# A change to a kernel

A Trainium2 kernel in raw Bass. Each change is traced through the code before it is run; then its result is given, and at the end why.

## The inputs

From the reference program:

~~~python
kernel_name = 'mk_decoder_preln_d1_seqx_r4_98bcc9'
~~~

The reference program's inputs, by name, type and shape:

~~~text
x: float32 [1, 2048, 256]
ctx_1024: float32 [1, 1601, 256]
L0_attn_Wq: float32 [256, 256]
L0_attn_Wk: float32 [256, 256]
L0_attn_Wv: float32 [256, 256]
L0_attn_Wo: float32 [256, 256]
L0_attn_Wg1: float32 [256, 16]
L0_attn_Wg2: float32 [16, 256]
L0_attn_norm_w: float32 [256]
L0_xattn_W_q: float32 [256, 256]
L0_xattn_b_q: float32 [256]
L0_xattn_W_k: float32 [256, 256]
L0_xattn_b_k: float32 [256]
L0_xattn_W_v: float32 [256, 256]
L0_xattn_b_v: float32 [256]
L0_xattn_W_o: float32 [256, 256]
L0_xattn_b_o: float32 [256]
L0_ffn_keys: float32 [16, 256]
L0_ffn_w1: float32 [16, 1024, 256]
L0_ffn_b1: float32 [16, 1024]
L0_ffn_w2: float32 [16, 256, 1024]
L0_ffn_b2: float32 [16, 256]
L0_ffn_rw: float32 [16, 256]
L0_ffn_rb: float32 [16]
~~~

## The kernel

This version passes the check below. Parts that the changes do not touch are left out, as marked.

~~~python
from contextlib import ExitStack
import numpy as np
import concourse.bass as bass
from concourse import mybir
ALU = mybir.AluOpType
ACT = mybir.ActivationFunctionType
F32 = mybir.dt.float32
BF16 = mybir.dt.bfloat16
U32 = mybir.dt.uint32
I32 = mybir.dt.int32
AX_X = mybir.AxisListType.X
P = 128
N = 2048
D = 256
KD = D // P
H = 16
HD = D // H
BLK = 512
NB = N // BLK
CH = 128
NC = BLK // CH
FT = 2 * D // P
HPT = H // FT
KEYS = 1601
KT = -(-KEYS // P)
KEYP = KT * P
KPART = KEYP // 4
EXP = 16
TOPK = 4
F = 1024
# ... lines 31 to 61 left out
def decoder_layer(nc, d):
    with ExitStack() as ctx:
        def sb(name, shape, dt=F32):
            return ctx.enter_context(nc.sbuf_tensor(name, shape, dt))
        def sem(name):
            return ctx.enter_context(nc.semaphore(name))
        psum = ctx.enter_context(nc.psum_tensor("psum", [P, 8, BLK], F32))
        x_t = sb("x_t", [P, KD, N])
        const = sb("const", [P, 6, P])
        mean_w, ident, causal = const[:, 0, :], const[:, 1, :], const[:, 2, :]
        own_state, expert_no, head_rows, half_rows = const[:, 3, 0:64], const[:, 3, 64:64 + EXP], const[:, 3, 96:96 + HPT], const[:, 4, 0:2]
        eps_ln = sb("eps_ln", [P, 1])
        eps_rms = sb("eps_rms", [P, 1])
        ones = sb("ones", [P, BLK])
        cent = sb("cent", [P, KD, BLK])
        sq = sb("sq", [P, KD, BLK])
        lnv = sb("lnv", [P, BLK])
        rstd = sb("rstd", [P, BLK])
        xn = sb("xn", [P, KD, BLK])
# ... lines 81 to 83 left out
        x_wo = sb("x_wo", [P, KD, D])
        x_wq = sb("x_wq", [P, KD, D])
        x_bq = sb("x_bq", [P, KD])
        x_bo = sb("x_bo", [P, KD])
# ... lines 88 to 94 left out
        n_dram = nc.dram_tensor("minus_ones", (P * BLK // 2,), BF16, kind="Internal").ap()
        k_dram = nc.dram_tensor("k_parts", (3, D, KEYP), BF16, kind="Internal").ap()
        Q_PART, K_PART = (0, 0, 1, 1, 0, 2), (0, 1, 0, 1, 2, 0)
        NPR = len(Q_PART)
        SHIFT = NPR * HD
        assert SHIFT == 96
        kps, kk_in, kp0, kr0, kp1, kp2, k_out, k_sqd, k_lps, k_lmax, k_neg, ld_wk = (sem("k_" + n) for n in (
            "kps", "kk_in", "kp0", "kr0", "kp1", "kp2", "out", "sqd", "lps", "lmax", "neg", "ld_wk"))
        a_sems = []
        with ExitStack() as st, nc.Block() as block:
# ... lines 105 to 148 left out
            s_mean = sema("mean"); s_cent = sema("cent"); s_sq = sema("sq"); s_var = sema("var")
            s_lnv = sema("lnv"); s_rstd = sema("rstd"); s_xn = sema("xn")
# ... lines 151 to 186 left out
            def _(pool):
# ... lines 188 to 191 left out
                def padded_values(i):
                    for u in range(2):
                        pool.wait_ge(s_vpl, 2 * i + u + 1)
                        src = v_pl[:, 2 * u:2 * u + 2, 0:D].rearrange("p c (h e d) -> p c h e d", e=2, d=HD)
# ... lines 196 to 223 left out
            def _(act):
# ... lines 225 to 289 left out
                def context_keys(i):
                    for t in range(KD):
# ... lines 292 to 294 left out
                        act.activation(kk[:, t, i * KPART:(i + 1) * KPART], psum[:, 5 + t, 0:KPART], ACT.Identity,
                                       bias=x_bk[:, t:t + 1]).then_inc(kk_in, 1)
# ... lines 297 to 336 left out
            def _(dve):
                def centred(b):
                    dve.wait_ge(s_mean, b + 1)
                    dve.tensor_tensor(cent[:], x_t[:, :, b * BLK:(b + 1) * BLK], psum[:, 3:4, :].to_broadcast([P, KD, BLK]),
                                      ALU.subtract).then_inc(s_cent, 1)
                def normalised(b):
                    dve.wait_ge(s_rstd, b + 1)
                    dve.wait_ge(s_cent, b + 1)
                    dve.tensor_tensor(xa[:, b % 2], cent[:], rstd[:].unsqueeze(1).to_broadcast([P, KD, BLK]), ALU.mult).then_inc(s_xn, 1)
# ... lines 346 to 495 left out
            def _(pe):
                def mean(b):
                    for k in range(KD):
                        mm = pe.matmul(psum[:, 3, :], mean_w, x_t[:, k, b * BLK:(b + 1) * BLK], start=k == 0, stop=k == KD - 1)
                    mm.then_inc(s_mean, 1)
                def variance(b):
                    pe.wait_ge(s_sq, b + 1)
                    for k in range(KD):
                        mm = pe.matmul(psum[:, 4, :], mean_w, sq[:, k, :], start=k == 0, stop=k == KD - 1)
                    mm.then_inc(s_var, 1)
# ... lines 506 to 673 left out
        k_op = arena[:].bitcast(BF16).rearrange("p (h n) -> p h n", h=H)
# ... lines 675 to 677 left out
        q_dram = nc.dram_tensor("q_parts", (3, D, N), BF16, kind="Internal").ap()
        m_dram = nc.dram_tensor("shifts", (NB, H, BLK), BF16, kind="Internal").ap()
        s_qop = [sem("b_qop_%d" % g) for g in range(4)]
# ... lines 681 to 685 left out
        def load_query_shifts(sp, i, g, landed):
            heads = slice(4 * g, 4 * g + 4)
            sp.dma_start(q_op[SHIFT:SHIFT + 1, heads], m_dram[bass.ds(i, 1), heads]).then_inc(landed, 16)
        MAX_BOUND = 40.0
        exact = sb("exact", [1, 1], I32)
        with ExitStack() as st, nc.Block() as block:
            def sbk(name, shape, dt=F32):
                return st.enter_context(nc.sbuf_tensor(name, shape, dt))
            x_bv = sbk("x_bv", [P, D])
# ... lines 695 to 701 stand in the diff
            b_all = sbk("b_all", [H, 1])
            b_low = sbk("b_low", [H, 1])
# ... lines 704 to 733 stand in the diff
            @block.scalar
            def _(act):
                def squares(b):
                    act.wait_ge(s_cent, b + 1)
                    if b > 0:
                        act.wait_ge(s_var, b)
                    act.activation(sq[:], cent[:], ACT.Square).then_inc(s_sq, 1)
# ... lines 741 to 747 left out
                def queries(b):
                    for t in range(KD):
# ... lines 750 to 752 left out
                        act.activation(qq[:, t, :], psum[:, 2 + t, :], ACT.Identity, bias=q_bias[:, t:t + 1],
                                       scale=float(HD) ** -0.5).then_inc(s_qq, 1)
                    act.wait_ge(s_qq, KD * b + KD)
                    if b > 0:
                        act.wait_ge(s_qlp, b)
                    act.activation(q_sq[:], qq[:], ACT.Square).then_inc(s_qsq, 1)
                def shifts(b):
                    act.wait_ge(s_btop, b + 1)
# ... lines 761 to 766 stand in the diff
                for b in range(NB):
# ... lines 768 to 775 left out
            def _(dve):
                def centred(b):
                    dve.wait_ge(s_mean, b + 1)
                    dve.tensor_tensor(cent[:], x_t[:, :, b * BLK:(b + 1) * BLK], psum[:, 0:1, :].to_broadcast([P, KD, BLK]),
                                      ALU.subtract).then_inc(s_cent, 1)
                def normalised(b):
                    dve.wait_ge(s_rstd, b + 1)
                    dve.wait_ge(s_cent, b + 1)
                    if b > 0:
                        dve.wait_ge(s_qps, KD * b)
# ... lines 786 to 802 stand in the diff
                    dve.wait_ge(s_qlen, b + 1)
                    dve.tensor_reduce(b_top[:, b:b + 1], q_len[:, b, :], AX_X, ALU.max).then_inc(s_btop, 1)
                def values(kt):
                    rows = min(P, KEYS - kt * P)
                    dve.wait_ge(vps, kt + 1)
                    for e in range(2):
                        dve.tensor_tensor(v_pad[0:rows, kt].rearrange("p (u e j) d -> p u e j d", u=2, e=2)[:, :, e, :, HD * e:HD * e + HD],
                                          psum[0:rows, 4 + kt % 2, 0:D].rearrange("p (u e j d) -> p u e j d", u=2, e=2, d=HD)[:, :, e],
# ... lines 811 to 843 left out
            def _(pe):
                def mean(b):
                    if b > 0:
                        pe.wait_ge(s_lnv, b)
                    for k in range(KD):
                        mm = pe.matmul(psum[:, 0, :], mean_w, x_t[:, k, b * BLK:(b + 1) * BLK], start=k == 0, stop=k == KD - 1)
                    mm.then_inc(s_mean, 1)
                def variance(b):
                    pe.wait_ge(s_sq, b + 1)
                    for k in range(KD):
                        mm = pe.matmul(psum[:, 0, :], mean_w, sq[:, k, :], start=k == 0, stop=k == KD - 1)
                    mm.then_inc(s_var, 1)
# ... lines 856 to 870 left out
                def values(kt):
                    rows = min(P, KEYS - kt * P)
# ... lines 873 to 881 left out
                for b in range(NB):
                    variance(b)
# ... lines 884 to 886 left out
                    if b + 1 < NB:
                        mean(b + 1)
                    lengths(b)
# ... lines 890 to 895 stand in the diff
            mx_t = st.enter_context(nc.sbuf_tensor("mx_t", [H, BLK], BF16))
            x_q, x_ms, x_mx, x_mt, x_mn, x_out = (sem("x_" + n) for n in ("q", "ms", "mx", "mt", "mn", "out"))
# ... lines 898 to 903 stand in the diff
                            sp.dma_start(q_all[r * HD:(r + 1) * HD], q_dram[n].rearrange("(h j) n -> j h n", j=HD)[:, :, bass.ds(i * BLK, BLK)]).then_inc(x_q, 16)
                        sp.wait_ge(x_mn, i + 1)
                        sp.dma_start(m_dram[bass.ds(i, 1)].rearrange("o h n -> (o h) n"), mx_t[:]).then_inc(x_out, 16)
# ... lines 907 to 918 left out
            def _(dve):
                with dve.If(dve.value_load(exact[0:1, 0:1], min_val=0, max_val=1)):
                    with dve.Fori(0, NB) as i:
                        turned = dve.to_reg(i)
# ... lines 923 to 961 left out
        with ExitStack() as st:
            def sbb(name, shape, dt=F32):
                return st.enter_context(nc.sbuf_tensor(name, shape, dt))
# ... lines 965 to 967 left out
            on = sbb("on", [P, KD, BLK])
            sums_row = [[HD] * 32, [0] * 32]
            GR = KT * 4
            s_sc, s_ex, s_pv, s_os, s_dn, s_rd, s_odd, s_on, s_wps, s_x2 = (sem("b_" + n) for n in (
                "sc", "ex", "pv", "os", "dn", "rd", "odd", "on", "wps", "x2"))
            rconst = sbb("rconst", [P, NC * EXP + EXP + TILES + TT + 1])
            seg = rconst[:, 0:NC * EXP]
            region = rconst[:, NC * EXP:NC * EXP + EXP]
            tile_no = rconst[:, NC * EXP + EXP:NC * EXP + EXP + TILES]
            tok_no = rconst[:, NC * EXP + EXP + TILES:]
# ... lines 978 to 989 stand in the diff
            lg = sbb("lg", [P, NC, EXP])
            top = sbb("top", [P, NC, 8])
            tix = sbb("tix", [P, NC, 8], U32)
            tif = sbb("tif", [P, NC, TOPK])
            wx = sbb("wx", [P, NC, TOPK])
            wsum = sbb("wsum", [P, NC])
            oh = sbb("oh", [P, NC, TOPK, EXP])
            pick = sbb("pick", [P, NC, TOPK, EXP])
            chosen = sbb("chosen", [P, EXP, NC])
            upto = sbb("upto", [P, EXP, NC])
            base = sbb("base", [P, EXP])
            pos = sbb("pos", [P, EXP, NC])
            slot = sbb("slot", [P, NC, TOPK])
            slot_i = sbb("slot_i", [P, NC, TOPK], I32)
            slot_t = sbb("slot_t", [P, NC, TOPK])
            entry = sbb("entry", [P, NC, TOPK, 2])
            need_i = sbb("need_i", [P, EXP], I32)
            need = sbb("need", [P, EXP])
            ends = sbb("ends", [P, EXP])
# ... lines 1009 to 1021 stand in the diff
            w1 = arena[:, 0:2 * W1].rearrange("p (a n) -> p a n", a=2)
# ... lines 1023 to 1029 left out
            idx = sbb("idx", [P, 8], U32)
            yb = sbb("yb", [P, D])
# ... lines 1032 to 1034 left out
            l_xg = [seme("ld_xg_%d" % n) for n in range(4)]
            s_idx = seme("idx"); s_xt = seme("xt"); s_xgt = seme("xgt"); s_hp = seme("hp"); s_hid = seme("hid"); s_yp = seme("yp")
# ... lines 1037 to 1050 stand in the diff
                with sp.Fori(0, NB - 1) as i:
                    for g in range(4):
                        sp.wait_ge(s_sc, 2 * GR * i + 2 * KT * (g + 1))
                        load_query_parts(sp, i + 1, g)
                        load_query_shifts(sp, i + 1, g, s_qop[g])
                def expert(t):
                    return sp.value_load(e_int[0:1, bass.ds(t, 1)], min_val=0, max_val=EXP - 1)
# ... lines 1058 to 1092 left out
                sp.dma_start(d["out"].rearrange("o n c -> (o n) c"), y_rows[0:N]).then_inc(out_done, 16)
                sp.wait_ge(out_done, 16)
# ... lines 1095 to 1121 stand in the diff
                                                    in_=entry[:, c, k, :], in_offset=None).then_inc(s_scat, 16)
                pool.wait_ge(s_zout, 32)
                pool.wait_ge(s_yout, 16 * NB)
                pool.wait_ge(s_xout, 16 * NB)
                def gather(t, a):
                    at = pool.value_load(place[0:1, bass.ds(t, 1)], min_val=0, max_val=2 * SPAN - 2)
                    pool.tensor_copy(idx[:, a:a + 1], slots[:, bass.ds(at, 1)].bitcast(U32)).then_inc(s_idx, 1)
# ... lines 1129 to 1133 left out
                def add(t, a):
# ... lines 1135 to 1144 left out
                with pool.Fori(0, TILES // 8) as i:
                    for a in range(8):
# ... lines 1147 to 1149 left out
                        add(t, a)
                for t in range(TILES // 8 * 8, TILES):
                    if t + G < TILES:
                        pool.wait_ge(s_xt, t + 1)
                        gather(t + G, (t + G) % 8)
# ... lines 1155 to 1165 stand in the diff
                def steps(i, first):
                    for n in range(GR):
                        for e in range(2):
# ... lines 1169 to 1171 left out
                            if step >= 3:
                                act.wait_ge(s_pv, step - 2)
# ... lines 1174 to 1187 stand in the diff
                        act.wait_ge(s_hp, 2 * t + b + 1)
                        for f in range(FF // 2 * b, FF // 2 * (b + 1)):
                            act.activation(hid[:, a, f, :], psum[:, 2 * a + b, (f % 4) * P:(f % 4 + 1) * P], ACT.Gelu,
                                           bias=w1[:, a, KD * F + f:KD * F + f + 1]).then_inc(s_hid, 1)
                act.preload_act_table_set("gelu_and_others")
                with act.Fori(0, TILES // 2) as i:
# ... lines 1194 to 1198 left out
            def _(dve):
# ... lines 1200 to 1202 left out
                def heads(i, g):
# ... lines 1204 to 1210 left out
                    if g % 2 == 0:
                        dve.scalar_tensor_tensor(out=on[:, g // 2, :], in0=osb[:, 0, :], scalar=half_rows[:, 0:1], in1=rden[:],
                                                 op0=ALU.mult, op1=ALU.mult).then_inc(s_on, 1)
                    else:
                        dve.scalar_tensor_tensor(out=rden[:], in0=osb[:, 1, :], scalar=half_rows[:, 1:2], in1=rden[:],
                                                 op0=ALU.mult, op1=ALU.mult).then_inc(s_odd, 1)
                        dve.wait_ge(s_odd, 2 * i + g // 2 + 1)
                        dve.wait_ge(s_on, 4 * i + g)
                        dve.tensor_tensor(on[:, g // 2, :], on[:, g // 2, :], rden[:], ALU.add).then_inc(s_on, 1)
# ... lines 1220 to 1252 stand in the diff
                    for c in range(NC):
                        dve.max(top[:, c, :], lg[:, c, :]).then_inc(s_top, 1)
                    ordered = dve.to_reg(2 * NC * j + NC)
                    dve.wait_ge(ld_const, 16)
                    dve.wait_ge(s_top, ordered)
                    for c in range(NC):
                        dve.max_index(tix[:, c, :], top[:, c, :], lg[:, c, :]).then_inc(s_top, 1)
                def choice(j):
                    dve.tensor_tensor(wx[:], top[:, :, 0:TOPK], top[:, :, 0:1].to_broadcast([P, NC, TOPK]), ALU.subtract).then_inc(s_gap, 1)
                    dve.wait_ge(s_top, 2 * NC * j + 2 * NC)
                    dve.tensor_copy(tif[:], tix[:, :, 0:TOPK]).then_inc(s_oh, 1)
                    dve.wait_ge(s_oh, 3 * j + 1)
                    dve.tensor_tensor(oh[:].rearrange("p t j e -> p (t j) e"),
                                      tif[:].rearrange("p t j -> p (t j)").unsqueeze(2).to_broadcast([P, NC * TOPK, EXP]),
                                      expert_no.unsqueeze(1).to_broadcast([P, NC * TOPK, EXP]), ALU.is_equal).then_inc(s_oh, 1)
                    dve.wait_ge(s_oh, 3 * j + 2)
                    dve.tensor_reduce(chosen[:], oh[:].rearrange("p t j e -> p e t j"), AX_X, ALU.add).then_inc(s_oh, 1)
                def entries(j):
                    dve.wait_ge(s_scat, 16 * NC * TOPK * j)
                    dve.tensor_copy(entry[:, :, :, 0:1].bitcast(U32),
                                    tok_no[:, bass.ds(j * NC, NC)].unsqueeze(2).unsqueeze(3).to_broadcast([P, NC, TOPK, 1])).then_inc(s_entry, 1)
                    dve.wait_ge(s_exp, j + 1)
                    dve.tensor_reduce(wsum[:], wx[:], AX_X, ALU.add).then_inc(s_wsum, 1)
                    dve.wait_ge(s_wsum, 2 * j + 1)
                    dve.reciprocal(wsum[:], wsum[:]).then_inc(s_wsum, 1)
                    dve.wait_ge(s_wsum, 2 * j + 2)
# ... lines 1279 to 1287 stand in the diff
                    dve.tensor_tensor(pos[:], pos[:], within, ALU.add).then_inc(s_within, 1)
                    dve.wait_ge(s_within, 5 * j + 3)
                    dve.tensor_tensor(pos[:], pos[:], base[:].unsqueeze(2).to_broadcast([P, EXP, NC]), ALU.add).then_inc(s_within, 1)
                    dve.wait_ge(s_within, 5 * j + 4)
                    dve.tensor_tensor(base[:], base[:], upto[:, :, NC - 1], ALU.add).then_inc(s_within, 1)
                    dve.tensor_tensor(pick[:], oh[:], pos[:].rearrange("p e t -> p t e").unsqueeze(2).to_broadcast([P, NC, TOPK, EXP]),
                                      ALU.mult).then_inc(s_slot, 1)
# ... lines 1295 to 1298 left out
                    dve.wait_ge(s_slot, 7 * j + 3)
                    dve.tensor_scalar(slot_i[:], slot_i[:], 7, None, ALU.arith_shift_right).then_inc(s_slot, 1)
                    dve.wait_ge(s_slot, 7 * j + 4)
                    dve.tensor_scalar(slot_t[:], slot_i[:], float(1 - P * SPAN), None, ALU.mult).then_inc(s_slot, 1)
                    dve.wait_ge(s_slot, 7 * j + 5)
                    dve.scalar_tensor_tensor(out=slot_t[:], in0=slot[:], scalar=float(SPAN), in1=slot_t[:], op0=ALU.mult, op1=ALU.add).then_inc(s_slot, 1)
                    dve.wait_ge(s_slot, 7 * j + 6)
# ... lines 1306 to 1326 stand in the diff
                    sums(i, 3)
                    heads(i, 3)
# ... lines 1329 to 1351 stand in the diff
                dve.wait_ge(s_within, 5 * NB)
                dve.tensor_tensor(need[:], base[:], region, ALU.subtract).then_inc(s_etile, 1)
                dve.wait_ge(s_etile, 1)
                dve.tensor_scalar(need[:], need[:], float(P - 1), None, ALU.add).then_inc(s_etile, 1)
                dve.wait_ge(s_etile, 2)
                dve.tensor_copy(need_i[:], need[:]).then_inc(s_etile, 1)
                dve.wait_ge(s_etile, 3)
# ... lines 1359 to 1411 left out
            def _(pe):
                def scores(i, n):
                    g, kt = divmod(n, KT)
                    rows = min(P, KEYS - kt * P)
# ... lines 1416 to 1428 left out
                def weighted(i, n):
                    g, kt = divmod(n, KT)
                    rows = min(P, KEYS - kt * P)
# ... lines 1432 to 1434 left out
                    for j in range(4):
                        mm = pe.matmul(psum[32 * j:32 * j + 32, 6, :], v_pad[0:rows, kt, 4 * g + j, :], pr[0:rows, (GR * i + n) % 3, j, :],
                                       start=kt == 0, stop=kt == KT - 1)
                    mm.then_inc(s_pv, 1)
                def output(i, t):
                    pe.wait_ge(s_on, 4 * i + 4)
                    if t > 0:
                        pe.wait_ge(s_x2, KD * i + t)
# ... lines 1443 to 1499 stand in the diff
                        g, kt = divmod(n, KT)
                        scores(i, n)
                        if n > 0:
                            weighted(i, n - 1)
                        elif not first:
                            weighted(i - 1, GR - 1)
                        if first and n == 5:
                            key_lengths()
                        if first:
                            continue
                        j = i - 1
                        if n == 6:
# ... lines 1512 to 1532 stand in the diff
                for i in range(1, NB):
                    steps(i, False)
# ... lines 1535 to 1546 stand in the diff
                    s, rnd = (t % G, t // G + 1) if s is None else (s, rnd)
                    pe.wait_ge(l_xg[s], 16 * rnd)
                    for k in range(KD):
                        mm = pe.transpose(psum[:, 6 + s % 2, k * P:(k + 1) * P], xg[:, s, k * P:(k + 1) * P], ident)
                    mm.then_inc(s_xt, 1)
                def first(t, a, rnd):
# ... lines 1553 to 1560 left out
                def second(t, a, rnd):
                    pe.wait_ge(l_w2[a], 16 * rnd + 16)
                    pe.wait_ge(s_hid, FF * (t + 1))
                    for f in range(FF):
                        mm = pe.matmul(psum[:, 4 + a, 0:D], hid[:, a, f, :], w2[:, a, f, :], start=f == 0, stop=f == FF - 1)
# ... lines 1566 to 1571 stand in the diff
                with pe.Fori(0, LAST // G) as i:
                    for a in range(G):
                        t = G * i + a
                        pe.wait_ge(s_hid, FF * t)
                        first(t + 1, (a + 1) % 2, 2 * i + 1 + (a + 1) // 2)
# ... lines 1577 to 1585 left out
def layouts(i):
    rope, const = constants()
    def rows(w):
# ... lines 1589 to 1625 left out
~~~

## The check

Each version is built for the chip and then run in the instruction-level simulator with its race detector on. The run must end, and the outputs must be finite and agree with the reference within bounds. A version can fail by a data race, a semaphore race, a deadlock, NaN or inf, wrong values, a read of memory that it has not written, or a refusal by the build. The simulator fills memory that was never written with NaN and refuses most reads of bytes that still belong to an earlier tile.

## Change 1, to the kernel above

~~~diff
--- before.py
+++ after.py
@@ -695,7 +695,7 @@
             q_bias = sbk("q_bias", [P, KD])
             qq = sbk("qq", [P, KD, BLK])
             q_sq = sbk("q_sq", [P, KD, BLK])
-            qp = sbk("qp", [P, 3, KD, BLK], BF16)
+            qp = sbk("qp", [P, 2, 3, KD, BLK], BF16)
             q_len = sbk("q_len", [H, NB, BLK])
             shift = sbk("shift", [H, NB, BLK], BF16)
             b_top = sbk("b_top", [H, NB])
@@ -704,30 +704,30 @@
             k_row, vps, v_in, v_set, ld_bv = (sem("k_" + n) for n in ("row", "vps", "v_in", "v_set", "ld_bv"))
             s_mean, s_cent, s_sq, s_var, s_lnv, s_rstd, s_xn = (sem("q_" + n) for n in ("mean", "cent", "sq", "var", "lnv", "rstd", "xn"))
             s_bias, s_qps, s_qq, s_qp0, s_qr0, s_qp1, s_qp2 = (sem("q_" + n) for n in ("bias", "qps", "qq", "qp0", "qr0", "qp1", "qp2"))
-            s_qsq, s_qlp, s_qlen, s_btop, s_lnb, s_shift, s_bmax, s_few, s_flag, s_qout, s_mout = (sem("q_" + n) for n in (
-                "qsq", "qlp", "qlen", "btop", "lnb", "shift", "bmax", "few", "flag", "qout", "mout"))
+            s_qsq, s_qlp, s_qlen, s_btop, s_lnb, s_shift, s_bmax, s_few, s_flag, s_mout = (sem("q_" + n) for n in (
+                "qsq", "qlp", "qlen", "btop", "lnb", "shift", "bmax", "few", "flag", "mout"))
+            s_qout = [sem("q_qout_%d" % n) for n in range(2)]
+            def load_key_parts(engine, r):
+                engine.dma_start(k_op[r * HD:(r + 1) * HD], k_dram[K_PART[r]].rearrange("(h j) n -> j h n", j=HD)[:, :, 0:KEYS]).then_inc(k_row, 16)
             @block.sync
             def _(sp):
                 sp.dma_start(x_bv[:], d["x_bv"].partition_broadcast(P)).then_inc(ld_bv, 16)
                 sp.wait_ge(k_out, 16 + 16 * 3 * NB)
-                for r, n in enumerate(K_PART):
-                    sp.dma_start(k_op[r * HD:(r + 1) * HD], k_dram[n].rearrange("(h j) n -> j h n", j=HD)[:, :, 0:KEYS]).then_inc(k_row, 16)
-                sp.dma_start(k_op[SHIFT:SHIFT + 1], n_dram[0:H * KEYS].rearrange("(o h n) -> o h n", o=1, h=H)).then_inc(k_row, 16)
+                for r in (0, 1, 2):
+                    load_key_parts(sp, r)
                 for b in range(NB):
                     sp.wait_ge(s_qp1, b + 1)
                     sp.wait_ge(s_qp2, b + 1)
                     for n in range(3):
-                        sp.dma_start(q_dram[n].rearrange("(t p) n -> p t n", p=P)[:, :, b * BLK:(b + 1) * BLK], qp[:, n]).then_inc(s_qout, 16)
+                        sp.dma_start(q_dram[n].rearrange("(t p) n -> p t n", p=P)[:, :, b * BLK:(b + 1) * BLK], qp[:, b % 2, n]).then_inc(s_qout[b % 2], 16)
                     sp.wait_ge(s_shift, b + 1)
                     sp.dma_start(m_dram[b], shift[:, b, :]).then_inc(s_mout, 16)
-                    if b == 2:
-                        sp.wait_ge(s_qout, 16 * 3 * 3)
-                        sp.wait_ge(s_mout, 16 * 3)
+                    if b == 1:
+                        sp.wait_ge(s_qout[0], 16 * 3)
+                        sp.wait_ge(s_mout, 16 * 2)
                         for g in range(4):
                             load_query_parts(sp, 0, g)
                             load_query_shifts(sp, 0, g, s_qop[g])
-                sp.wait_ge(s_mout, 16 * NB)
-                sp.wait_ge(s_qout, 16 * 3 * NB)
             @block.gpsimd
             def _(pool):
                 pool.memset(v_pad[:], 1.0).then_inc(v_set, 1)
@@ -761,6 +761,10 @@
                     act.activation(q_len[:, b, :], q_len[:, b, :], ACT.Ln).then_inc(s_lnb, 1)
                     act.wait_ge(s_lnb, b + 1)
                     act.activation(shift[:, b, :], q_len[:, b, :], ACT.Exp, scale=0.5).then_inc(s_shift, 1)
+                act.wait_ge(k_out, 16 + 16 * 3 * NB)
+                for r in (3, 4, 5):
+                    load_key_parts(act, r)
+                act.dma_start(k_op[SHIFT:SHIFT + 1], n_dram[0:H * KEYS].rearrange("(o h n) -> o h n", o=1, h=H)).then_inc(k_row, 16)
                 act.wait_ge(s_bias, 1)
                 squares(0)
                 deviations(0)
@@ -786,17 +790,17 @@
                     dve.tensor_tensor(xn[:], cent[:], rstd[:].unsqueeze(1).to_broadcast([P, KD, BLK]), ALU.mult).then_inc(s_xn, 1)
                 def first_parts(b):
                     dve.wait_ge(s_qq, KD * b + KD)
-                    if b > 0:
-                        dve.wait_ge(s_qout, 48 * b)
-                    dve.tensor_copy(qp[:, 0], qq[:]).then_inc(s_qp0, 1)
+                    if b > 1:
+                        dve.wait_ge(s_qout[b % 2], 48 * (b // 2))
+                    dve.tensor_copy(qp[:, b % 2, 0], qq[:]).then_inc(s_qp0, 1)
                     dve.wait_ge(s_qp0, b + 1)
                     dve.wait_ge(s_qsq, b + 1)
-                    dve.tensor_tensor(qq[:], qq[:], qp[:, 0], ALU.subtract).then_inc(s_qr0, 1)
+                    dve.tensor_tensor(qq[:], qq[:], qp[:, b % 2, 0], ALU.subtract).then_inc(s_qr0, 1)
                 def other_parts(b):
                     dve.wait_ge(s_qr0, b + 1)
-                    dve.tensor_copy(qp[:, 1], qq[:]).then_inc(s_qp1, 1)
+                    dve.tensor_copy(qp[:, b % 2, 1], qq[:]).then_inc(s_qp1, 1)
                     dve.wait_ge(s_qp1, b + 1)
-                    dve.tensor_tensor(qp[:, 2], qq[:], qp[:, 1], ALU.subtract).then_inc(s_qp2, 1)
+                    dve.tensor_tensor(qp[:, b % 2, 2], qq[:], qp[:, b % 2, 1], ALU.subtract).then_inc(s_qp2, 1)
                 def bounds(b):
                     dve.wait_ge(s_qlp, b + 1)
                     dve.tensor_scalar(q_len[:, b, :], psum[0:H, 6, :], k_len[:, 0:1], 1e-12, ALU.mult, ALU.add).then_inc(s_qlen, 1)
@@ -890,6 +894,10 @@
                     values(3 * b + 3)
                 pe.wait_ge(s_bmax, 2)
                 pe.matmul(psum[0:1, 7, 0:1], b_low[:], ones[0:H, 0:1], start=True, stop=True).then_inc(s_few, 1)
+        def queries_out(engine):
+            engine.wait_ge(s_qout[0], 16 * 3 * (NB // 2))
+            engine.wait_ge(s_qout[1], 16 * 3 * (NB // 2))
+            engine.wait_ge(s_mout, 16 * NB)
         with ExitStack() as st, nc.Block() as block:
             q_all = st.enter_context(nc.sbuf_tensor("q_all", [P, H, BLK], BF16))
             mx = st.enter_context(nc.sbuf_tensor("mx", [P, NC, H], F32))
@@ -898,6 +906,9 @@
             @block.sync
             def _(sp):
                 with sp.If(sp.value_load(exact[0:1, 0:1], min_val=0, max_val=1)):
+                    queries_out(sp)
+                    for g in range(4):
+                        sp.wait_ge(s_qop[g], 16 * (NPR + 1))
                     with sp.Fori(0, NB) as i:
                         sp.wait_ge(x_ms, H * NC * i)
                         for r, n in enumerate(Q_PART):
@@ -978,12 +989,17 @@
             keys = sbb("keys", [P, KD, EXP])
             rw = sbb("rw", [P, KD, EXP])
             rt = sbb("rt", [P, KD, EXP])
+            rtc = sbb("rtc", [P, KD, EXP])
+            bn = sbb("bn", [P, NC, 6])
+            mv = sbb("mv", [P, NC, 2])
+            ln4 = sbb("ln4", [P, NC])
+            rs4 = sbb("rs4", [P, NC])
+            nsq = sbb("nsq", [P, NC])
+            lgc = sbb("lgc", [P, NC, EXP])
             ksq = sbb("ksq", [P, KD, EXP])
             rb = sbb("rb", [P, EXP])
             cst = sbb("cst", [P, EXP])
-            neg = sbb("neg", [P, EXP])
             room = ctx_t[:].rearrange("p k n -> p (k n)")
-            x2b = room[:, 0:KD * BLK].rearrange("p (k n) -> p k n", k=KD)
             x2r = room[:, KD * BLK:KD * BLK + NC * D].rearrange("p (t n) -> p t n", t=NC)
             xr = room[:, KD * BLK + NC * D:KD * BLK + 2 * NC * D].rearrange("p (t n) -> p t n", t=NC)
             pad = room[:, KD * BLK + NC * D:KD * BLK + NC * D + 2 * SPAN].rearrange("p (t c) -> p t c", c=2)
@@ -1009,13 +1025,12 @@
             jump = sbb("jump", [P, TILES])
             cmp_e = pr[:, 0].rearrange("p j n -> p (j n)")[:, 0:TILES * EXP].rearrange("p (t e) -> p t e", e=EXP)
             l_r, s_set, s_pad, s_zout, s_cps, s_pre = (sem("r_" + n) for n in ("ld", "set", "pad", "zout", "cps", "pre"))
-            s_mean, s_cent, s_sq, s_var, s_lnv, s_rstd, s_xn, s_xsq, s_lps, s_lg = (sem("r_" + n) for n in (
-                "mean", "cent", "sq", "var", "lnv", "rstd", "xn", "xsq", "lps", "lg"))
-            s_x2b, s_x2p, s_x2r, s_yout, s_xtp, s_xr, s_xout = (sem("r_" + n) for n in ("x2b", "x2p", "x2r", "yout", "xtp", "xr", "xout"))
-            s_entry = sem("r_entry")
+            s_bn, s_ag, s_lnv, s_rstd, s_nsq, s_lps, s_lgc, s_lg = (sem("r_" + n) for n in (
+                "bn", "ag", "lnv", "rstd", "nsq", "lps", "lgc", "lg"))
+            s_x2p, s_x2r, s_yout, s_xr, s_xout = (sem("r_" + n) for n in ("x2p", "x2r", "yout", "xr", "xout"))
+            s_top, s_gap, s_exp, s_oh, s_wsum, s_entry, s_cnt, s_within, s_slot, s_scat, s_etile = (sem("r_" + n) for n in (
+                "top", "gap", "exp", "oh", "wsum", "entry", "cnt", "within", "slot", "scat", "etile"))
             nc.clear_and_free_semaphores(a_sems)
-            s_top, s_gap, s_exp, s_oh, s_wsum, s_cnt, s_within, s_slot, s_scat, s_etile, s_pair = (sem("r_" + n) for n in (
-                "top", "gap", "exp", "oh", "wsum", "cnt", "within", "slot", "scat", "etile", "pair"))
             def seme(name):
                 return sem("e_" + name)
             W1, W2 = KD * F + FF, FF * D
@@ -1037,14 +1052,17 @@
             s_yb = seme("yb"); s_y = seme("y"); s_add = seme("add")
             G = 4
             LAST = TILES - 1
+            def own_bank(j, n):
+                return n if j == NB - 1 else 7
             block = st.enter_context(nc.Block())
             @block.sync
             def _(sp):
+                queries_out(sp)
                 sp.dma_start(keys[:], d["f_keys"]).then_inc(l_r, 16)
                 sp.dma_start(rw[:], d["f_rw"]).then_inc(l_r, 16)
                 sp.dma_start(rb[:], d["f_rb"].partition_broadcast(P)).then_inc(l_r, 16)
                 sp.dma_start(rconst[:], d["rconst"]).then_inc(l_r, 16)
-                sp.wait_ge(s_set, 4)
+                sp.wait_ge(s_set, 3)
                 sp.dma_start(slot_rows.rearrange("(p t) c -> p t c", p=P), pad).then_inc(s_pad, 16)
                 sp.dma_start(xn_rows[N:N + P], x2r[:, 0]).then_inc(s_zout, 16)
                 sp.dma_start(y_rows[N:N + P], x2r[:, 1]).then_inc(s_zout, 16)
@@ -1095,27 +1113,18 @@
             @block.gpsimd
             def _(pool):
                 pool.wait_ge(s_pad, 16)
-                with pool.Fori(0, NB) as j:
-                    rows = bass.ds(j * BLK, BLK)
-                    pool.wait_ge(s_x2, KD * j + KD)
-                    pool.tensor_copy(x2b, x_t[:, :, rows]).then_inc(s_x2b, 1)
-                    pool.wait_ge(s_cent, j + 1)
-                    pool.tensor_tensor(sq[:], cent[:], cent[:], ALU.mult).then_inc(s_pair, 1)
-                    pool.wait_ge(s_pair, 2 * j + 1)
-                    pool.tensor_tensor(sq[:, 0, :], sq[:, 0, :], sq[:, 1, :], ALU.add).then_inc(s_sq, 1)
+                for j in range(NB):
+                    rows = slice(j * BLK, (j + 1) * BLK)
                     pool.wait_ge(s_x2r, 2 * j + 2)
                     pool.dma_start(y_rows[rows].rearrange("(t p) c -> p t c", p=P), x2r).then_inc(s_yout, 16)
-                    pool.wait_ge(s_xn, j + 1)
-                    pool.tensor_tensor(sq[:], xn[:], xn[:], ALU.mult).then_inc(s_pair, 1)
-                    pool.wait_ge(s_pair, 2 * j + 2)
-                    pool.tensor_tensor(sq[:, 0, :], sq[:, 0, :], sq[:, 1, :], ALU.add).then_inc(s_xsq, 1)
-                    turned = pool.to_reg(2 * j + 2)
-                    pool.wait_ge(s_pad, 16)
-                    pool.wait_ge(s_xr, turned)
+                    pool.wait_ge(s_rstd, j + 1)
+                    if j > 0:
+                        pool.wait_ge(s_xout, 16 * j)
+                    for c in range(NC):
+                        pool.tensor_scalar(xr[:, c], x2r[:, c], mv[:, c, 0:1], rs4[:, c:c + 1], ALU.subtract, ALU.mult).then_inc(s_xr, 1)
+                    pool.wait_ge(s_xr, NC * j + NC)
                     pool.dma_start(xn_rows[rows].rearrange("(t p) c -> p t c", p=P), xr).then_inc(s_xout, 16)
-                    placed = pool.to_reg(7 * j + 7)
-                    pool.wait_ge(s_pad, 16)
-                    pool.wait_ge(s_slot, placed)
+                    pool.wait_ge(s_slot, 7 * j + 7)
                     for c in range(NC):
                         for k in range(TOPK):
                             pool.indirect_dma_start(out=slot_rows, out_offset=bass.IndirectOffsetOnAxis(ap=slot_i[:, c, k:k + 1].bitcast(U32), axis=0),
@@ -1155,11 +1164,17 @@
                     add(t, t % 8)
             @block.scalar
             def _(act):
+                def last_rows(u):
+                    if u == 0:
+                        act.wait_ge(s_yout, 16 * (NB - 1))
+                        act.wait_ge(s_xr, NC * (NB - 1))
+                    act.wait_ge(s_bn, NC * (NB - 1) + 2 * u + 2)
+                    act.activation(x2r[:, 2 * u:2 * u + 2], psum[:, 2 + u, :].rearrange("p (t n) -> p t n", t=2), ACT.Copy).then_inc(s_x2r, 1)
                 def deviations(j):
-                    act.wait_ge(s_var, j + 1)
-                    act.activation(lnv[:], psum[:, 7, :], ACT.Ln, bias=eps_ln[:, 0:1]).then_inc(s_lnv, 1)
+                    act.wait_ge(s_ag, NC * j + NC)
+                    act.activation(ln4[:], mv[:, :, 1], ACT.Ln, bias=eps_ln[:, 0:1]).then_inc(s_lnv, 1)
                     act.wait_ge(s_lnv, j + 1)
-                    act.activation(rstd[:], lnv[:], ACT.Exp, scale=-0.5).then_inc(s_rstd, 1)
+                    act.activation(rs4[:], ln4[:], ACT.Exp, scale=-0.5).then_inc(s_rstd, 1)
                 def weights(j):
                     act.wait_ge(s_gap, j + 1)
                     act.activation(wx[:], wx[:], ACT.Exp).then_inc(s_exp, 1)
@@ -1174,14 +1189,17 @@
                             rows = min(P, KEYS - (n % KT) * P)
                             b = 2 * (p % 3)
                             act.activation(pr[0:rows, step % 3, 2 * e:2 * e + 2, :], psum[0:rows, b:b + 2, :], ACT.Exp).then_inc(s_ex, 1)
-                        if n == 21 and not first:
+                        if n == 25 and not first:
                             deviations(i - 1)
-                        if n == 43 and not first:
+                        if n == 35 and not first:
                             weights(i - 1)
+                queries_out(act)
                 steps(0, True)
                 for i in range(1, NB):
                     steps(i, False)
+                last_rows(0)
                 deviations(NB - 1)
+                last_rows(1)
                 weights(NB - 1)
                 def hidden(t, a):
                     for b in range(2):
@@ -1220,33 +1238,40 @@
                 def residual(i):
                     for t in range(KD):
                         dve.wait_ge(s_wps, KD * i + t + 1)
-                        dve.scalar_tensor_tensor(out=x_t[:, t, bass.ds(i * BLK, BLK)], in0=psum[:, 7, :], scalar=x_bo[:, t:t + 1],
+                        dve.scalar_tensor_tensor(out=x_t[:, t, bass.ds(i * BLK, BLK)], in0=psum[:, own_bank(i, t), :], scalar=x_bo[:, t:t + 1],
                                                  in1=x_t[:, t, bass.ds(i * BLK, BLK)], op0=ALU.add, op1=ALU.add).then_inc(s_x2, 1)
-                def centred(j):
-                    dve.wait_ge(s_mean, j + 1)
-                    dve.wait_ge(s_x2, KD * j + KD)
-                    dve.tensor_tensor(cent[:], x_t[:, :, bass.ds(j * BLK, BLK)], psum[:, 7:8, :].to_broadcast([P, KD, BLK]),
-                                      ALU.subtract).then_inc(s_cent, 1)
+                def statistics(j, u, rows):
+                    for c in range(2):
+                        dve.bn_stats(bn[:, 2 * u + c, :], rows[:, c]).then_inc(s_bn, 1)
+                    for c in range(2):
+                        dve.wait_ge(s_bn, NC * j + 2 * u + c + 1)
+                        dve.bn_aggr(mv[:, 2 * u + c, :], bn[:, 2 * u + c, :]).then_inc(s_ag, 1)
                 def residual_rows(j):
                     dve.wait_ge(s_zout, 32)
-                    dve.wait_ge(s_yout, 16 * j)
+                    if j > 0:
+                        dve.wait_ge(s_yout, 16 * j)
+                        dve.wait_ge(s_xr, NC * j)
                     for u in range(2):
                         dve.wait_ge(s_x2p, 2 * j + u + 1)
-                        dve.tensor_copy(x2r[:, 2 * u:2 * u + 2], psum[:, 7, :].rearrange("p (t n) -> p t n", t=2)).then_inc(s_x2r, 1)
-                def normalised(j):
+                        rows = psum[:, own_bank(j, 2 + u), :].rearrange("p (t n) -> p t n", t=2)
+                        if j < NB - 1:
+                            dve.tensor_copy(x2r[:, 2 * u:2 * u + 2], rows).then_inc(s_x2r, 1)
+                            dve.wait_ge(s_x2r, 2 * j + u + 1)
+                            rows = x2r[:, 2 * u:2 * u + 2]
+                        statistics(j, u, rows)
+                def best(j):
                     dve.wait_ge(s_rstd, j + 1)
-                    dve.wait_ge(s_lps, j)
-                    dve.tensor_tensor(xn[:], cent[:], rstd[:].unsqueeze(1).to_broadcast([P, KD, BLK]), ALU.mult).then_inc(s_xn, 1)
-                def normalised_rows(j):
-                    dve.wait_ge(s_pad, 16)
-                    dve.wait_ge(s_xout, 16 * j)
-                    for u in range(2):
-                        dve.wait_ge(s_xtp, 2 * j + u + 1)
-                        dve.tensor_copy(xr[:, 2 * u:2 * u + 2], psum[:, 7, :].rearrange("p (t n) -> p t n", t=2)).then_inc(s_xr, 1)
-                def best(j):
+                    dve.tensor_tensor(nsq[:], mv[:, :, 1], rs4[:], ALU.mult).then_inc(s_nsq, 1)
                     dve.wait_ge(s_lps, j + 1)
-                    dve.tensor_tensor(lg[:], psum[:, 7, 0:NC * EXP].rearrange("p (t e) -> p t e", t=NC),
-                                      cst[:].unsqueeze(1).to_broadcast([P, NC, EXP]), ALU.add).then_inc(s_lg, 1)
+                    dve.tensor_tensor(lg[:], psum[:, own_bank(j, 4), 0:NC * EXP].rearrange("p (t e) -> p t e", t=NC),
+                                      rs4[:].unsqueeze(2).to_broadcast([P, NC, EXP]), ALU.mult).then_inc(s_lgc, 1)
+                    dve.wait_ge(s_nsq, 2 * j + 1)
+                    dve.scalar_tensor_tensor(out=nsq[:], in0=nsq[:], scalar=float(D), in1=rs4[:], op0=ALU.mult, op1=ALU.mult).then_inc(s_nsq, 1)
+                    dve.wait_ge(s_nsq, 2 * j + 2)
+                    dve.tensor_tensor(lgc[:], cst[:].unsqueeze(1).to_broadcast([P, NC, EXP]), nsq[:].unsqueeze(2).to_broadcast([P, NC, EXP]),
+                                      ALU.subtract).then_inc(s_lgc, 1)
+                    dve.wait_ge(s_lgc, 2 * j + 2)
+                    dve.tensor_tensor(lg[:], lg[:], lgc[:], ALU.add).then_inc(s_lg, 1)
                     summed = dve.to_reg(j + 1)
                     dve.wait_ge(ld_const, 16)
                     dve.wait_ge(s_lg, summed)
@@ -1279,9 +1304,9 @@
                     dve.tensor_tensor(entry[:, :, :, 1:2].rearrange("p t j o -> p t (j o)"), wx[:], wsum[:].unsqueeze(2).to_broadcast([P, NC, TOPK]),
                                       ALU.mult).then_inc(s_entry, 1)
                     dve.wait_ge(s_cnt, j + 1)
-                    total = psum[:, 7, 0:EXP * NC].rearrange("p (e t) -> p e t", e=EXP)
-                    within = psum[:, 7, EXP * NC:2 * EXP * NC].rearrange("p (e t) -> p e t", e=EXP)
-                    dve.tensor_tensor_scan(upto[:].rearrange("p e t -> p (e t)"), seg, psum[:, 7, 0:EXP * NC], 0.0, ALU.mult, ALU.add).then_inc(s_within, 1)
+                    total = psum[:, own_bank(j, 5), 0:EXP * NC].rearrange("p (e t) -> p e t", e=EXP)
+                    within = psum[:, own_bank(j, 5), EXP * NC:2 * EXP * NC].rearrange("p (e t) -> p e t", e=EXP)
+                    dve.tensor_tensor_scan(upto[:].rearrange("p e t -> p (e t)"), seg, psum[:, own_bank(j, 5), 0:EXP * NC], 0.0, ALU.mult, ALU.add).then_inc(s_within, 1)
                     dve.wait_ge(s_within, 5 * j + 1)
                     dve.tensor_tensor(pos[:], upto[:], total, ALU.subtract).then_inc(s_within, 1)
                     dve.wait_ge(s_within, 5 * j + 2)
@@ -1306,21 +1331,16 @@
                     dve.wait_ge(s_entry, 2 * j + 3)
                     dve.tensor_copy(slot_i[:], slot_t[:]).then_inc(s_slot, 1)
                 def steps(i, first):
-                    if not first:
-                        centred(i - 1)
                     sums(i, 0)
                     heads(i, 0)
                     if not first:
-                        normalised(i - 1)
                         residual_rows(i - 1)
                     sums(i, 1)
                     heads(i, 1)
                     if not first:
-                        normalised_rows(i - 1)
                         best(i - 1)
+                        choice(i - 1)
                     sums(i, 2)
-                    if not first:
-                        choice(i - 1)
                     heads(i, 2)
                     if not first:
                         entries(i - 1)
@@ -1329,23 +1349,20 @@
                     residual(i)
                 dve.memset(pad, 0.0).then_inc(s_set, 1)
                 dve.memset(x2r[:, 0:2], 0.0).then_inc(s_set, 1)
-                dve.memset(neg[:], -1.0).then_inc(s_set, 1)
                 dve.wait_ge(l_r, 16 * 4)
-                dve.wait_ge(s_set, 3)
+                dve.wait_ge(s_set, 2)
                 dve.tensor_copy(pad[:, :, 0:1].bitcast(U32), tok_no[:, TT:TT + 1].unsqueeze(1).to_broadcast([P, SPAN, 1])).then_inc(s_set, 1)
                 dve.tensor_copy(base[:], region).then_inc(s_entry, 1)
                 dve.tensor_tensor(ksq[:], keys[:], keys[:], ALU.mult).then_inc(s_pre, 1)
                 dve.scalar_tensor_tensor(out=rt[:], in0=keys[:], scalar=2.0, in1=rw[:], op0=ALU.mult, op1=ALU.add).then_inc(s_pre, 1)
                 dve.wait_ge(s_cps, 1)
                 dve.tensor_tensor(cst[:], rb[:], psum[:, 7, 0:EXP], ALU.subtract).then_inc(s_pre, 1)
-                dve.wait_ge(s_pre, 3)
+                dve.tensor_tensor(rtc[:], rt[:], psum[:, 7, EXP:2 * EXP].unsqueeze(1).to_broadcast([P, KD, EXP]), ALU.subtract).then_inc(s_pre, 1)
+                dve.wait_ge(s_pre, 4)
                 steps(0, True)
                 for i in range(1, NB):
                     steps(i, False)
-                centred(NB - 1)
                 residual_rows(NB - 1)
-                normalised(NB - 1)
-                normalised_rows(NB - 1)
                 best(NB - 1)
                 choice(NB - 1)
                 entries(NB - 1)
@@ -1443,57 +1460,39 @@
                     elif i > 0:
                         pe.wait_ge(s_within, 5 * i)
                     else:
-                        pe.wait_ge(s_pre, 3)
+                        pe.wait_ge(s_pre, 4)
                     for u in range(KD):
-                        mm = pe.matmul(psum[:, 7, :], x_wo[:, u, t * P:(t + 1) * P], on[:, u, :], start=u == 0, stop=u == KD - 1)
+                        mm = pe.matmul(psum[:, own_bank(i, t), :], x_wo[:, u, t * P:(t + 1) * P], on[:, u, :], start=u == 0, stop=u == KD - 1)
                     mm.then_inc(s_wps, 1)
-                def mean(j):
+                def residual_turned(j, u):
                     pe.wait_ge(s_x2, KD * j + KD)
-                    for k in range(KD):
-                        mm = pe.matmul(psum[:, 7, :], mean_w, x_t[:, k, bass.ds(j * BLK, BLK)], start=k == 0, stop=k == KD - 1)
-                    mm.then_inc(s_mean, 1)
-                def variance(j, reader, read):
-                    pe.wait_ge(reader, read)
-                    pe.wait_ge(s_sq, j + 1)
-                    pe.matmul(psum[:, 7, :], mean_w, sq[:, 0, :], start=True, stop=True).then_inc(s_var, 1)
-                def turned(j, u, src, done):
+                    if u > 0 and j < NB - 1:
+                        pe.wait_ge(s_x2r, 2 * j + 1)
                     for c in range(2):
                         for k in range(KD):
-                            mm = pe.transpose(psum[:, 7, c * D + k * P:c * D + (k + 1) * P],
-                                              src[:, k, (2 * u + c) * P:(2 * u + c + 1) * P], ident)
-                    mm.then_inc(done, 1)
-                def residual_turned(j, u, reader=s_lnv):
-                    pe.wait_ge(s_x2b, j + 1)
-                    if u == 0:
-                        pe.wait_ge(reader, j + 1)
-                    else:
-                        pe.wait_ge(s_x2r, 2 * j + 1)
-                    turned(j, u, x2b, s_x2p)
-                def normalised_turned(j, u):
-                    pe.wait_ge(s_xn, j + 1)
-                    if u == 0:
+                            mm = pe.transpose(psum[:, own_bank(j, 2 + u), c * D + k * P:c * D + (k + 1) * P],
+                                              x_t[:, k, j * BLK + (2 * u + c) * P:j * BLK + (2 * u + c + 1) * P], ident)
+                    mm.then_inc(s_x2p, 1)
+                def logits(j):
+                    if j < NB - 1:
                         pe.wait_ge(s_x2r, 2 * j + 2)
-                    else:
-                        pe.wait_ge(s_xr, 2 * j + 1)
-                    turned(j, u, xn, s_xtp)
-                def logits(j):
-                    pe.wait_ge(s_xr, 2 * j + 2)
-                    pe.wait_ge(s_xsq, j + 1)
                     for c in range(NC):
                         for k in range(KD):
-                            pe.matmul(psum[:, 7, c * EXP:(c + 1) * EXP], xn[:, k, c * P:(c + 1) * P], rt[:, k, :], start=k == 0, stop=False)
-                        mm = pe.matmul(psum[:, 7, c * EXP:(c + 1) * EXP], sq[:, 0, c * P:(c + 1) * P], neg[:], start=False, stop=True)
+                            mm = pe.matmul(psum[:, own_bank(j, 4), c * EXP:(c + 1) * EXP], x_t[:, k, j * BLK + c * P:j * BLK + (c + 1) * P], rtc[:, k, :],
+                                           start=k == 0, stop=k == KD - 1)
                     mm.then_inc(s_lps, 1)
                 def counts(j):
                     pe.wait_ge(s_lg, j + 1)
                     pe.wait_ge(s_oh, 3 * j + 3)
                     picked = chosen[:].rearrange("p e t -> p (e t)")
-                    pe.matmul(psum[:, 7, 0:EXP * NC], ones[:, 0:P], picked, start=True, stop=True)
-                    pe.matmul(psum[:, 7, EXP * NC:2 * EXP * NC], causal, picked, start=True, stop=True).then_inc(s_cnt, 1)
+                    pe.matmul(psum[:, own_bank(j, 5), 0:EXP * NC], ones[:, 0:P], picked, start=True, stop=True)
+                    pe.matmul(psum[:, own_bank(j, 5), EXP * NC:2 * EXP * NC], causal, picked, start=True, stop=True).then_inc(s_cnt, 1)
                 def key_lengths():
                     pe.wait_ge(s_pre, 2)
                     for k in range(KD):
-                        mm = pe.matmul(psum[:, 7, 0:EXP], ones[:, 0:P], ksq[:, k, :], start=k == 0, stop=k == KD - 1)
+                        pe.matmul(psum[:, 7, 0:EXP], ones[:, 0:P], ksq[:, k, :], start=k == 0, stop=k == KD - 1)
+                    for k in range(KD):
+                        mm = pe.matmul(psum[:, 7, EXP:2 * EXP], mean_w, rt[:, k, :], start=k == 0, stop=k == KD - 1)
                     mm.then_inc(s_cps, 1)
                 def steps(i, first):
                     for n in range(GR):
@@ -1512,21 +1511,13 @@
                             output(j, 0)
                         elif n == 9:
                             output(j, 1)
-                        elif n == 12:
-                            mean(j)
+                        elif n == 18:
+                            residual_turned(j, 0)
                         elif n == 20:
-                            variance(j, s_cent, j + 1)
-                        elif n == 22:
-                            residual_turned(j, 0)
-                        elif n == 25:
                             residual_turned(j, 1)
-                        elif n == 33:
-                            normalised_turned(j, 0)
-                        elif n == 35:
-                            normalised_turned(j, 1)
+                        elif n == 23:
+                            logits(j)
                         elif n == 37:
-                            logits(j)
-                        elif n == 46:
                             counts(j)
                 pe.wait_ge(k_row, 16 * NPR + 16)
                 steps(0, True)
@@ -1535,12 +1526,8 @@
                 weighted(NB - 1, GR - 1)
                 output(NB - 1, 0)
                 output(NB - 1, 1)
-                mean(NB - 1)
-                residual_turned(NB - 1, 0, s_cent)
+                residual_turned(NB - 1, 0)
                 residual_turned(NB - 1, 1)
-                variance(NB - 1, s_x2r, 2 * NB)
-                normalised_turned(NB - 1, 0)
-                normalised_turned(NB - 1, 1)
                 logits(NB - 1)
                 counts(NB - 1)
                 def gathered(t, s=None, rnd=None):
@@ -1566,6 +1553,7 @@
                     mm.then_inc(s_yp, 1)
                     pe.wait_ge(s_y, t)
                 pe.wait_ge(s_within, 5 * NB)
+                pe.wait_ge(s_x2r, 2 * NB)
                 gathered(0)
                 first(0, 0, 1)
                 gathered(1)
~~~

### Trace

1. Hunks in order.
- `qp` gains a two-slot axis; `s_qout` becomes a list of two; key part loads split between sp and act (`k_row`); the first query load moves from b == 2 to b == 1; the closing waits of block two move into `queries_out`.
- `queries_out` plus `s_qop` waits enter the exact branch; sp and act of the last block call `queries_out` too.
- New tiles `rtc, bn, mv, ln4, rs4, nsq, lgc`; `neg` and `x2b` go. Semaphores are regrouped ahead of `clear_and_free_semaphores`.
- Pool is unrolled and makes `xr` itself; act gains `last_rows`; DVE uses `bn_stats`/`bn_aggr` and algebraic logits; PE drops mean, variance and normalised transposes; `own_bank` spreads the last block over banks 0-5.

2. `qp` slots. b=0,1 write slots 0,1 unguarded. b=2 waits `s_qout[0]` >= 48, the three DMAs of b=0; b=3 waits `s_qout[1]` >= 48. Can b=2's own DMAs meet the first wait? They are issued only after `s_qp1/s_qp2` reach 3, behind that wait. Final totals are 2·48 = 96 each, equal to `16 * 3 * (NB // 2)`.

3. Early query load. At b=1 sp has issued only m_out 0 and 1, so 32 means both landed; `s_qout[0]` 48 means columns 0:512 of all three parts landed. That is all `load_query_parts(0)` needs. What else the `q_op` bytes hold is in left-out lines.

4. `k_row`: three on sp and four on act give 112 = `16 * NPR + 16`. Act itself waits `k_out` first, so its DRAM reads are ordered.

5. Does `qp` or `shift`, freed with block two, get overwritten while its DMA still reads? In the last block sp waits `queries_out` before any load. Act waits before its first `pr` write. DVE starts with `memset(pad)` and `memset(x2r[:, 0:2])`, both inside `ctx_t`, which is not one of the new `sbb` tiles; its next writes stand behind `l_r` 64, which sp issues after `queries_out`. Pool waits `s_pad`, issued later still. In the exact branch sp waits before loading `q_all`, and before rewriting `m_dram` it waits the `s_qop` loads that read it. What the branch's other engines write before `x_q` is left out.

6. Preamble counts. `s_set`: pad, x2r, then the token copy make 3; DVE waits 2, sp waits 3. `s_pre`: ksq, rt, cst, rtc make 4. `key_lengths` waits 2 (ksq, rt) and writes columns 0:16 then 16:32 of bank 7. The second `start` clears bits, but the first group is finished and its data stay. `rtc` reads `rt` after `s_cps`, itself behind `s_pre` 2.

7. Mathematics. `mean_w` averages `rt` over D, so x·(rt − mean rt) = x·rt − mean(x)·sum(rt); times rstd this is xn·rt. The squared norm is D·var·rstd², which the two `nsq` steps form. `cst` is rb − ||k||². The sum matches the removed formula: 2xn·k + xn·rw − ||xn||² + cst. `bn_aggr` supplies mean in column 0 and variance in column 1, as used by Ln with eps. The Trainium skill does not describe the layout of these two instructions.

8. Bank 7 for j < 3. `output(j,0)` waits `s_within` 5j, after the scan and both reads of the previous counts. t=1 waits `s_x2` 2j+1. `residual_turned(j,0)` waits 2j+2; u=1 waits `s_x2r` 2j+1; `logits` waits 2j+2; `counts` waits `s_lg` j+1, behind the only PSUM read of the logits. Every handover has its wait.

9. Last block, j=3: banks 0,1 output, 2,3 rows, 4 logits, 5 counts. Could PE overwrite scores that act still exponentiates? `output` waits `s_on` 16; the final heads need the final weighted sums, which consume the final `pr`. The exact wait in `weighted` is left out, but the data chain runs through that exponential.

10. ACT and VectorE reading one bank at once is a collision by the Trainium skill's PSUM page. `last_rows(0)` waits `s_bn` 12+2=14: both statistics reads of bank 2 are finished; DVE goes on with bank 3. `last_rows(1)` waits 16. No overlap on a bank. Before `first` reuses banks 0-3, PE waits `s_within` 20 and `s_x2r` 8.

11. `x2r` changes writer. DVE makes increments 1..6, act 7 and 8. Can act's increments satisfy pool's wait for 6? Act first waits `s_yout` 48, whose third DMA follows pool's wait for 6. So no. Act's overwrite also waits `s_xr` 12 for pool's reads, and `s_bn` 14 covers DVE's earlier reads.

12. `mv` and `rs4`. Pool reads them for j after `s_rstd` j+1. DVE's next `bn_aggr` follows `s_xr` NC·(j+1), because `residual_rows(j+1)` waits it; act's next `rs4` follows the resulting `s_ag`. DVE's `best(j)` reads precede on its own queue and are waited through `s_nsq` and `s_lgc`. Act's Ln reading `mv` finished before `s_rstd`, which `best` waited on.

13. Pool operands: `x2r`, `mv`, `rs4`, `xr` are all SBUF, fp32 `[P, 1]` scalars, so the ban on GpSimd touching PSUM is respected. `xr` shares bytes with `pad`; the opening `s_pad` 16 closes that, and `s_xout` 16j guards reuse. The scatter waits `s_slot` 7j+7, which itself follows `s_entry` 2j+3.

14. Deadlock in a middle trip, i=2, j=1, GR=52. PE n=6,9 gives `s_wps`; the DVE residual ended its previous trip. PE n=18 gives `s_x2p`; DVE, after group 0 (weighted ends at n=13), copies; n=20 and n=23 follow. Act at n=25 waits `s_ag` 8, fed by rows from n=20. DVE then needs group 1, ending at PE n=26, and runs `best` and `choice`. Act n=35 waits `s_gap` 2, given by `choice`. PE n=37 waits `s_oh` 6, also from `choice`, now placed before `sums(i, 2)`, which needs PE n=39. The moved `choice` avoids a cycle. Pool j=0 finished `s_xr` before its `s_slot` wait, so `residual_rows(1)` proceeds.

15. Tail: act waits `s_yout` 48 and `s_xr` 12 from pool trip 2, then `s_bn` 14 from DVE, which in trip 3 reads PSUM directly and needs no act copy. `deviations(3)` waits `s_ag` 16. PE's `residual_turned(3,1)` skips the copy wait because bank 3 is separate. It ends.

16. Build. `qp` grows 6144 bytes only in block two's scope; the last block's small tiles add about 0.5 KiB. Semaphores before the clear grow by about seven, with fewer in all afterwards. Neither total can be formed from the printed lines. Left-out lines may name a removed semaphore; none printed does.

17. Weighing: the riskiest new access is act's copy from the banks that `bn_stats` reads into `x2r`, closed by `act.wait_ge(s_bn, NC * (NB - 1) + 2 * u + 2)` with the `s_yout` and `s_xr` waits. No fault survives; residual doubt lies in space, semaphore count and unprinted lines. The forecast is a pass.

Verdict before the run: it passes the check (chance of passing: 80 in 100).

### Result

The version passed the check.

## Why change 1 passed

A near version failed with a semaphore race:

~~~text
SemaphoreRace: DVE (I-5568) increments semaphore 121:r_top from 0 to 1 but is not ordered after Pool (I-2928), which cleared it: on hardware the increment may land before that and be discarded.
~~~

From that version to this one:

~~~diff
--- before.py
+++ after.py
@@ -1029,8 +1029,7 @@
                 "bn", "ag", "lnv", "rstd", "nsq", "lps", "lgc", "lg"))
             s_x2p, s_x2r, s_yout, s_xr, s_xout = (sem("r_" + n) for n in ("x2p", "x2r", "yout", "xr", "xout"))
-            s_entry = sem("r_entry")
+            s_top, s_gap, s_exp, s_oh, s_wsum, s_entry, s_cnt, s_within, s_slot, s_scat, s_etile = (sem("r_" + n) for n in (
+                "top", "gap", "exp", "oh", "wsum", "entry", "cnt", "within", "slot", "scat", "etile"))
             nc.clear_and_free_semaphores(a_sems)
-            s_top, s_gap, s_exp, s_oh, s_wsum, s_cnt, s_within, s_slot, s_scat, s_etile = (sem("r_" + n) for n in (
-                "top", "gap", "exp", "oh", "wsum", "cnt", "within", "slot", "scat", "etile"))
             def seme(name):
                 return sem("e_" + name)
~~~

The place that could break is the set of semaphores that take over numbers released by `nc.clear_and_free_semaphores(a_sems)`. The near version creates `s_top` after that call. Its message says DVE increments `r_top` from 0 to 1 unordered after Pool, "which cleared it". The increment is likely the first `dve.max(top[:, c, :], lg[:, c, :]).then_inc(s_top, 1)`.

Before the change `s_top` was also created after the clear, but `logits` held `pe.wait_ge(s_xsq, j + 1)`. Pool raised `s_xsq` itself, later in its stream than the clear, and `best` waited `s_lps`, so Pool came first.

The change removes that link. For j = 0 the new `logits` waits `s_x2r`, raised by DVE; `s_rstd` comes from act. `residual_rows` waits `s_yout` and `s_xr` only `if j > 0`. No printed wait on this path needs Pool.

The passing version creates `s_top` through `s_etile` before the call, while the `a_sems` numbers are still held, so that clear does not touch them. The two versions differ in nothing else.

The deciding rule, that an increment must be ordered after the clear of its semaphore, comes from the message. The discarded increment on hardware is the message's claim, not run.

The trace in hindsight. The forecast was right. Steps 8, 10, 11 and 14 close the bank 7 handovers, the act and DVE reads, the `x2r` writers and the middle trip; their counts hold (14 and 16 on `s_bn`, 48 on `s_yout`, n = 13, 26 and 39).

The real risk was left untested. Step 1 notes that semaphores are "regrouped ahead of" the clear, and step 16 only counts them; no step asks whether a first increment follows Pool's clear. Steps 3, 5, 9 and 16 lean on left-out lines, and step 7 on an undocumented layout of `bn_aggr`. The pass settles the doubts about space and semaphore count for the build, and that layout for the simulator only.

To carry over. When a change removes an engine's part in a chain and semaphores are created after a clear that this engine performs, trace each such semaphore's first increment by another engine back to a wait on the engine that clears, or check that it is created before the clear releases the numbers.
